# Splitting the Vector engine's share of the held gate/up weight low-part cuts into two pieces spread over consecutive tiles of the second-norm loop

A Trainium2 kernel in raw Bass, reviewed for correctness before it was run.

## The reference

~~~python
import numpy as np
import jax
import jax.numpy as jnp
def _softmax(x, axis=-1):
    return jax.nn.softmax(x, axis=axis)
def _gelu(x):
    return jax.nn.gelu(x, approximate=True)
def _silu(x):
    return jax.nn.silu(x)
def _sigmoid(x):
    return jax.nn.sigmoid(x)
def _layernorm(x, axis=-1, eps=1e-05):
    m = jnp.mean(x, axis=axis, keepdims=True)
    v = jnp.var(x, axis=axis, keepdims=True)
    return (x - m) / jnp.sqrt(v + eps)
def _scatter_add(tgt, idx, src, axis=0):
    return tgt.at[idx].add(src)
def _segment_sum(src, seg, n):
    return jax.ops.segment_sum(src, seg, n)
kernel_name = 'mk_xattn_ffn_d1_seqx_r4_061976'
def setup_inputs(seed: int=0):
    np.random.seed(seed)
    _w = jnp.asarray
    def _rec_inputs():
        import jax
        import jax.numpy as jnp
        _rk = jax.random.key(seed)
        x = 7.22e-05 + 1 * jax.random.normal(jax.random.fold_in(_rk, 1), (8, 256, 512), jnp.float32)
        _lenS = 256 - jax.random.randint(jax.random.fold_in(_rk, 7), (8,), 0, max(1, 256 // 4) + 1, jnp.int32)
        _lenS2 = 256 - jax.random.randint(jax.random.fold_in(_rk, 8), (8,), 0, max(1, 256 // 4) + 1, jnp.int32)
        _ctx_2048P = jax.random.normal(jax.random.fold_in(_rk, 11), (8, 16, 512), jnp.float32)
        _ctx_2048c = jax.random.dirichlet(jax.random.fold_in(_rk, 511), 0.3 * jnp.ones((16,), jnp.float32), (8, 256))
        _ctx_2048t = jnp.einsum('bsk,bkd->bsd', _ctx_2048c, _ctx_2048P)
        _ctx_2048t = _ctx_2048t * jax.lax.rsqrt(jnp.mean(jnp.square(_ctx_2048t)) + 1e-12) * 0.953939
        ctx_2048 = 4.13588e-05 + 0.999923 * (_ctx_2048t + 0.3 * jax.random.normal(jax.random.fold_in(_rk, 611), (8, 256, 512), jnp.float32))
        return (x, ctx_2048)
    x, ctx_2048 = _rec_inputs()
    def _L0_xattn_setup():
        import jax, jax.numpy as jnp
        import numpy as np
        import math
        EMBED = 512
        HEADS = 32
        GROUPS = 8
        GROUP_HEADS = HEADS // GROUPS
        HEAD_DIM = EMBED // HEADS
        B, S = (4, 256)
        key = jax.random.key(seed)
        ks = jax.random.split(key, 8)
        sc = 0.02
        return {'q': jax.random.normal(ks[0], (B, S, EMBED), jnp.float32), 'k': jax.random.normal(ks[1], (B, S, EMBED), jnp.float32), 'v': jax.random.normal(ks[2], (B, S, EMBED), jnp.float32), 'Wq': jax.random.normal(ks[3], (EMBED, EMBED), jnp.float32) * sc, 'Wk': jax.random.normal(ks[4], (GROUPS * HEAD_DIM, EMBED), jnp.float32) * sc, 'Wv': jax.random.normal(ks[5], (GROUPS * HEAD_DIM, EMBED), jnp.float32) * sc, 'Wfc': jax.random.normal(ks[6], (EMBED, EMBED), jnp.float32) * sc, 'bfc': jnp.zeros((EMBED,), jnp.float32)}
    _L0_xattn_all = _L0_xattn_setup()
    _L0_xattn_in = {k: v for k, v in _L0_xattn_all.items() if k in ('Wq', 'Wk', 'Wv', 'Wfc', 'bfc')}
    del _L0_xattn_all
    def _L0_ffn_setup():
        import jax, jax.numpy as jnp
        import numpy as np
        N_EXPERTS = 8
        TOP_K = 2
        N_GROUP = 4
        TOPK_GROUP = 2
        ROUTED_SCALE = 1.0
        def _group_limited_topk(scores):
            T, N = scores.shape
            E = N // N_GROUP
            group_scores = scores.reshape(T, N_GROUP, E).max(axis=-1)
            _, gidx = jax.lax.top_k(group_scores, TOPK_GROUP)
            gmask = jax.nn.one_hot(gidx, N_GROUP, dtype=scores.dtype).sum(1)
            smask = jnp.repeat(gmask, E, axis=1)
            masked = jnp.where(smask > 0, scores, jnp.zeros((), scores.dtype))
            topk_w, topk_i = jax.lax.top_k(masked, TOP_K)
            return (topk_w, topk_i)
        key = jax.random.key(seed)
        ks = jax.random.split(key, 8)
        B, S, H, F, FS, N = (2, 256, 512, 352, 704, N_EXPERTS)
        std = jnp.float32(0.02)
        return {'hidden_states': jax.random.normal(ks[0], (B, S, H), jnp.float32), 'gate_weight': jax.random.normal(ks[1], (N, H), jnp.float32) * std, 'gate_w': jax.random.normal(ks[2], (N, F, H), jnp.float32) * std, 'up_w': jax.random.normal(ks[3], (N, F, H), jnp.float32) * std, 'down_w': jax.random.normal(ks[4], (N, H, F), jnp.float32) * std, 'sh_gate_w': jax.random.normal(ks[5], (FS, H), jnp.float32) * std, 'sh_up_w': jax.random.normal(ks[6], (FS, H), jnp.float32) * std, 'sh_down_w': jax.random.normal(ks[7], (H, FS), jnp.float32) * std}
    _L0_ffn_all = _L0_ffn_setup()
    _L0_ffn_in = {k: v for k, v in _L0_ffn_all.items() if k in ('gate_weight', 'gate_w', 'up_w', 'down_w', 'sh_gate_w', 'sh_up_w', 'sh_down_w')}
    del _L0_ffn_all
    return {'x': x, 'ctx_2048': ctx_2048, 'L0_xattn_Wq': _L0_xattn_in['Wq'], 'L0_xattn_Wk': _L0_xattn_in['Wk'], 'L0_xattn_Wv': _L0_xattn_in['Wv'], 'L0_xattn_Wfc': _L0_xattn_in['Wfc'], 'L0_xattn_bfc': _L0_xattn_in['bfc'], 'L0_ffn_gate_weight': _L0_ffn_in['gate_weight'], 'L0_ffn_gate_w': _L0_ffn_in['gate_w'], 'L0_ffn_up_w': _L0_ffn_in['up_w'], 'L0_ffn_down_w': _L0_ffn_in['down_w'], 'L0_ffn_sh_gate_w': _L0_ffn_in['sh_gate_w'], 'L0_ffn_sh_up_w': _L0_ffn_in['sh_up_w'], 'L0_ffn_sh_down_w': _L0_ffn_in['sh_down_w']}
def reference(x, ctx_2048, L0_xattn_Wq, L0_xattn_Wk, L0_xattn_Wv, L0_xattn_Wfc, L0_xattn_bfc, L0_ffn_gate_weight, L0_ffn_gate_w, L0_ffn_up_w, L0_ffn_down_w, L0_ffn_sh_gate_w, L0_ffn_sh_up_w, L0_ffn_sh_down_w):
    import jax
    import jax.numpy as jnp
    def _L0_xattn_ref(q, k, v, Wq, Wk, Wv, Wfc, bfc):
        import jax, jax.numpy as jnp
        import numpy as np
        import math
        EMBED = 512
        HEADS = 32
        GROUPS = 8
        GROUP_HEADS = HEADS // GROUPS
        HEAD_DIM = EMBED // HEADS
        B, S = (4, 256)
        N, S_, _ = q.shape
        qh = (q @ Wq.T).reshape(N, S_, HEADS, HEAD_DIM).transpose(0, 2, 1, 3)
        kh = (k @ Wk.T).reshape(N, S_, GROUPS, HEAD_DIM).transpose(0, 2, 1, 3)
        vh = (v @ Wv.T).reshape(N, S_, GROUPS, HEAD_DIM).transpose(0, 2, 1, 3)
        kh = jnp.repeat(kh, GROUP_HEADS, axis=1)
        vh = jnp.repeat(vh, GROUP_HEADS, axis=1)
        score = jnp.einsum('bhqd,bhkd->bhqk', qh, kh) / math.sqrt(HEAD_DIM)
        attn = jax.nn.softmax(score, axis=-1)
        out = jnp.einsum('bhqk,bhkd->bhqd', attn, vh)
        out = out.transpose(0, 2, 1, 3).reshape(N, S_, EMBED)
        return out @ Wfc.T + bfc
    def _L0_ffn_ref(hidden_states, gate_weight, gate_w, up_w, down_w, sh_gate_w, sh_up_w, sh_down_w):
        import jax, jax.numpy as jnp
        import numpy as np
        N_EXPERTS = 8
        TOP_K = 2
        N_GROUP = 4
        TOPK_GROUP = 2
        ROUTED_SCALE = 1.0
        def _group_limited_topk(scores):
            T, N = scores.shape
            E = N // N_GROUP
            group_scores = scores.reshape(T, N_GROUP, E).max(axis=-1)
            _, gidx = jax.lax.top_k(group_scores, TOPK_GROUP)
            gmask = jax.nn.one_hot(gidx, N_GROUP, dtype=scores.dtype).sum(1)
            smask = jnp.repeat(gmask, E, axis=1)
            masked = jnp.where(smask > 0, scores, jnp.zeros((), scores.dtype))
            topk_w, topk_i = jax.lax.top_k(masked, TOP_K)
            return (topk_w, topk_i)
        B, S, H = hidden_states.shape
        h = hidden_states.reshape(-1, H)
        logits = h.astype(jnp.float32) @ gate_weight.astype(jnp.float32).T
        scores = jax.nn.softmax(logits, axis=-1)
        topk_w, topk_i = _group_limited_topk(scores)
        topk_w = (topk_w * ROUTED_SCALE).astype(h.dtype)
        wmat = (jax.nn.one_hot(topk_i, N_EXPERTS, dtype=topk_w.dtype) * topk_w[..., None]).sum(axis=1)
        g = jnp.einsum('th,nfh->ntf', h, gate_w)
        u = jnp.einsum('th,nfh->ntf', h, up_w)
        e = jnp.einsum('ntf,nhf->nth', jax.nn.silu(g) * u, down_w)
        routed = jnp.einsum('nth,tn->th', e, wmat)
        sg = h @ sh_gate_w.T
        su = h @ sh_up_w.T
        shared = jax.nn.silu(sg) * su @ sh_down_w.T
        return (routed + shared).reshape(B, S, H)
    x = x + _L0_xattn_ref(_layernorm(x, axis=-1), ctx_2048, ctx_2048, L0_xattn_Wq, L0_xattn_Wk, L0_xattn_Wv, L0_xattn_Wfc, L0_xattn_bfc)
    x = x + _L0_ffn_ref(_layernorm(x, axis=-1), L0_ffn_gate_weight, L0_ffn_gate_w, L0_ffn_up_w, L0_ffn_down_w, L0_ffn_sh_gate_w, L0_ffn_sh_up_w, L0_ffn_sh_down_w)
    return x
_drawn_inputs = setup_inputs
def setup_inputs(seed=0):
    import zlib
    import numpy as np
    out = dict(_drawn_inputs(seed))
    spreads = {'L0_xattn_bfc': (0.0, 0.1)}
    factors = {'L0_xattn_Wq': 7.54,
     'L0_xattn_Wk': 7.594,
     'L0_ffn_gate_weight': 5.648,
     'L0_ffn_gate_w': 4.899,
     'L0_ffn_up_w': 4.799,
     'L0_ffn_down_w': 4.803,
     'L0_ffn_sh_gate_w': 4.299,
     'L0_ffn_sh_up_w': 4.216,
     'L0_ffn_sh_down_w': 4.208}
    for name, (base, spread) in spreads.items():
        noise = np.random.default_rng([zlib.crc32(name.encode()), seed]).standard_normal(out[name].shape)
        drawn = base * np.exp(spread * noise) if base else spread * noise
        out[name] = jnp.asarray(drawn.astype(out[name].dtype))
    for name, factor in factors.items():
        out[name] = (out[name] * factor).astype(out[name].dtype)
    return out
~~~

## The kernel before

This version passed the check below.

Parts that the change does not touch are left out, as marked.

~~~python
from contextlib import ExitStack
import concourse.bass as bass
from concourse import mybir
F32 = mybir.dt.float32
BF16 = mybir.dt.bfloat16
I32 = mybir.dt.int32
F16 = mybir.dt.float16
ALU = mybir.AluOpType
ACT = mybir.ActivationFunctionType
AX = mybir.AxisListType
P = 128
D = 512
KD = D // P
BATCH, SEQ = 8, 256
T = BATCH * SEQ
TILES = T // P
HEADS, GROUPS, HD = 32, 8, 16
HPG = HEADS // GROUPS
SCALE = HD ** -0.5
EPS = 1e-5
NE, F = 8, 352
SH = 2
FT = [(0, 128), (128, 128), (256, 96)]
GU_W = KD * 2 * F
HALF = GU_W // 2
CUTS = 2 * (NE + SH)
X_SCALE = 1024.0
TOP_EXP = 14
NF = len(FT)
FP = NF * P
DN_W = NF * D
ROOT_BITS = float(0x5F3759DF + (15 << 23))
SINGLES = 2 * T // P - NE // 2
SLOTS = SINGLES + NE
OWN = P // 2
LIN = SINGLES * P
OWN0 = LIN + NE * OWN
BLOCKS, BT = 4, 512
TPB = BT // P
KQ = 1 + KD
PARTS_Q = (0, 0, 1)
PARTS_K = (0, 1, 0)
STACK = len(PARTS_Q) * HD
ROWS = STACK + 2
SIDES, SIDE = 2, P // 2
MG, HH, UB = 2, 2, BT // SEQ
UG = MG * UB
UNITS = BLOCKS * KD
NM = 2 * SIDES * MG * HH * UB
XT_BANKS = (6, 7, 1, 2)
Q_BANKS = ((1, 2, 3, 4),) * 3 + ((2, 3, 4, 2),)
ONE = 2.0 ** 15
Q_CUT = 2.0 ** -20
K_TOP = 11
FILLS = 4
VW = 32
FREE = 16
HELD = 5
CUTS_P2 = CUTS - 2 * HELD
EARLY = TILES // 2
CUT_W = 8
DN_TOPS = NE + SH + 1
PA, PB, PC = SH * EARLY, SLOTS, SH * (TILES - EARLY)
def build(nc, x, ctxT, wqT, wkvT, wfcT, bfc, gwT, wgu, wdn, out):
    def dram(name, shape, dt=F32):
        return nc.dram_tensor(name, shape, dt, kind="Internal").ap()
# ... lines 67 to 79 left out
    with ExitStack() as ctx:
        def sb(name, shape, dt=F32):
            return ctx.enter_context(nc.sbuf_tensor("sb_" + name, shape, dt))
        def sem(name):
            return ctx.enter_context(nc.semaphore(name))
        psum = ctx.enter_context(nc.psum_tensor("psum", [P, 8 * 512], F32))
# ... lines 86 to 95 left out
        RING = (0, 1, 2, 3, 4, 0, 1, 3, 2, 0)
        RING_AFTER = {5: 0, 6: 1, 7: 3, 8: 2, 9: 5}
# ... lines 98 to 146 left out
        stage_p3 = [words(KV_0 + s * HALF, HALF) for s in range(2)] + [words(DN0 + DN_W, HALF)]
        assert KV_0 + 2 * HALF <= P3_0
        at = P3_0
        wfc_sb = words(at, KD * D).rearrange("p (k n) -> p k n", k=KD)
# ... lines 151 to 186 left out
        w_inv_i = sb("w_inv_i", [P, NE + SH], I32)
        w_scale, w_inv = w_scale_i[:].bitcast(F32), w_inv_i[:].bitcast(F32)
        inv_slot = sb("inv_slot", [P, SLOTS + 1, 2])
        inv_now = sb("inv_now", [P, 2, 2])
# ... lines 191 to 213 left out
        WQ = BLOCKS
# ... lines 215 to 217 left out
        MXT = 2 * P
# ... lines 219 to 314 left out
        gu_ld = [sem(f"gu_ld{s}") for s in range(3)]
        gu_first, gu_scaled, gu_cut, gu_cut_v = sem("gu_first"), sem("gu_scaled"), sem("gu_cut"), sem("gu_cut_v")
        ln16_done, xt_first, x_cut_high = sem("ln16_done"), sem("xt_first"), sem("x_cut_high")
        soft_in, soft_exp, sel_done, pre_ready, slots_done, offs_done = (
# ... lines 319 to 324 left out
        SX_SEEN = MAX_SEEN + 16 * EARLY // 2
# ... lines 326 to 337 left out
        GU_BANKS = [(0, 1), (2, 3)]
        Y_BANKS = [4, 5]
        last_hT = [bank[6 + a].bitcast(F16)[:, 0:FP].rearrange("p (j t) -> p j t", j=NF) for a in range(2)]
        XT_BANK, FIRST_ROWS = 7, 4
        TOTAL = PA + PB + PC
        last_y = [bank[b] for b in GU_BANKS[TOTAL % 2]]
        LAST_PAR = (TOTAL - 1) % 2
        SUM_FIRST = 2
        EARLY_AT = {(1, 1): (0,), (2, 1): (1,), (3, 0): (2,), (4, 0): (3, 4), (5, 0): (5,), (6, 0): (6, 7)}
# ... lines 347 to 356 left out
        def _(sp):
# ... lines 358 to 371 left out
            def load_half(h):
                if h >= 4:
                    sp.wait_ge(half_max_done, h - 3)
                sp.dma_start(max_stage[h % 4], wgu[h // 2, :, h % 2 * HALF:(h % 2 + 1) * HALF]).then_inc(max_ld[h % 4], 16)
            load_ctx(0)
            for s in range(2):
# ... lines 378 to 517 left out
                sp.wait_ge(ota_ready, t + 1)
                sp.wait_ge(lnt_stored[t % 2], FREE + 16)
                sp.dma_start(first_xT[t % 2], xnT_dram[t % 2]).then_inc(sx_ld[t % 2], 16)
                store_xn2(t, t % 2)
            def h_rows(w):
                s = w % 2
                sp.wait_ge(h_cut, w + 1)
                if w >= 2:
                    sp.wait_ge(dn_done, w - 1)
                sp.dma_start(hT[s][:].rearrange("p a j t -> p (a j) t"), h_sb[s][:].bitcast(F16),
                             transpose=True).then_inc(hT_ld[s], 16)
            store_lnT(TILES - 2, 0)
            h_rows(0)
            store_lnT(TILES - 1, 1)
            for s in range(2):
                sp.wait_ge(lnt_stored[s], FREE + 16 * TILES // 2)
                sp.wait_ge(x2_stored[s], FREE + 16 * TILES // 2)
                sp.wait_ge(xn2_stored[s], FREE + 16 * TILES // 2)
            def load_shared(t, s):
                sp.dma_start(xT[s], tile_of(xnT_dram, t)).then_inc(sx_ld[s], 16)
            def load_res_x2(t, s):
                sp.dma_start(tok_in[s], tile_of(x2_dram, t)).then_inc(x2_ld[s], 16)
            def store_base(t, s):
                sp.wait_ge(y_evac, 2 * t + 2)
                sp.dma_start(tile_of(x2_dram, t), tok_in[s]).then_inc(base_st[s], 16)
            for t in range(2):
                load_shared(t + 2, t)
            for w in range(B0):
                t, c = w // 2, w % 2
                if c == 1 and 2 <= t < EARLY - 2:
                    sp.wait_ge(u_ready, w + 1)
                    load_shared(t + 2, t % 2)
                if w >= 4 and c == 0:
                    store_base(t - 2, t % 2)
                if w > 0:
                    h_rows(w)
                if w == 1:
                    for s in range(2):
                        load_res_x2(s, s)
                    sp.wait_ge(dn_cut, SH)
                if w == 2:
                    sp.wait_ge(gu_cut, CUTS - HELD)
                    sp.wait_ge(gu_cut_v, HELD)
                    sp.wait_ge(fc_ready, TILES)
                    sp.wait_ge(xb_done, TILES)
                if w == 6:
                    sp.wait_ge(u_ready, 4)
                if 1 <= w < 8:
                    load_down(w - 1)
                if w == 2 * (EARLY - 3) + 1:
                    sp.wait_ge(table_ready, 1)
                    load_down(NE - 1)
                if w >= 5 and c == 1 and t < EARLY:
                    sp.wait_ge(base_st[t % 2], 16 * ((t - 2) // 2 + 1))
                    load_res_x2(t, t % 2)
            def load_late(m, s):
                sp.dma_start(late_xT[s], tile_of(xnT_dram, m + EARLY)).then_inc(lx_ld[s], 16)
            def store_slots(n, s):
                sp.wait_ge(y_evac, B0 + 1 + n)
                sp.dma_start(tile_of(slot_y_tiles, n), mid[s]).then_inc(y_st[s], 16)
            def load_res(t, q):
                sp.dma_start(res_out[q], tile_of(x2_dram, t)).then_inc(cx2_ld[q % 4], 16)
            def store_out(t, q):
                sp.dma_start(tile_of(out_tiles, t), gather_2[q]).then_inc(out_st[q % 4], 16)
            def slot_rows(m, s):
                sp.wait_ge(xt_ready, m + 1)
                sp.wait_ge(u_ready, B0 + m - 1)
                sp.dma_start(xT[s].rearrange("p (k t) -> p k t", t=P), x16[s], transpose=True).then_inc(sx_ld[s], 16)
            def load_pair(m, side):
                if m < EARLY:
                    load_res(m + side * EARLY, 2 * m + side)
            for w in range(B0, C0):
                if w == B0:
                    store_base(EARLY - 2, 0)
                h_rows(w)
                if w == B0 + 1:
                    store_base(EARLY - 1, 1)
                if w >= B0 + 2:
                    store_slots(w - B0 - 2, w % 2)
                m = w - B0 + 3
                if FIRST_ROWS <= m < SLOTS:
                    slot_rows(m, m % 2)
                if w == C0 - 8:
                    sp.wait_ge(dn_cut, SH + NE)
                    for s in range(2):
# ... lines 603 to 647 left out
        def _(pool):
# ... lines 649 to 676 left out
            for n in range(2, BLOCKS):
                pool.wait_ge(ln_scales, n - 1)
                for a in range(TPB):
                    nc.gpsimd.tensor_scalar(x_in[n % 3][:, a, :], x_in[n % 3][:, a, :], mvs[n % 2][:, a, 0:1],
                                            rstds[n % 2][:, a:a + 1], ALU.subtract, ALU.mult).then_inc(ln_pool, 1)
            cut_order = list(range(2 * HELD, CUTS)) + list(range(2 * HELD))
            def load_cut(c):
                h = cut_order[c]
                nc.gpsimd.dma_start(stage_p2[c % 2], wgu[h // 2, :, h % 2 * HALF:(h % 2 + 1) * HALF]).then_inc(gu_ld[c % 2], 16)
            def load_held(h):
                nc.gpsimd.dma_start(stage_p3[h % 3], wgu[h // 2, :, h % 2 * HALF:(h % 2 + 1) * HALF]).then_inc(gu_ld[h % 3], 16)
            def scaled_weights(c):
                return stage_p2[c % 2] if c < CUTS_P2 else stage_p3[(c - CUTS_P2) % 3], w_scale[:, cut_order[c] // 2:cut_order[c] // 2 + 1]
            def scale_weights(c):
                stage, scale = scaled_weights(c)
                pool.wait_ge(gu_first, c + 1)
                nc.gpsimd.tensor_tensor(stage, stage, scale.broadcast_to([P, HALF]), ALU.mult).then_inc(gu_scaled, 1)
            def pool_cuts(c):
                return c + 1 if c < CUTS_P2 else CUTS_P2 + (c - CUTS_P2) // 2 + 1
            def second_part(c):
                stage, _ = scaled_weights(c)
                high, low = cut_place(cut_order[c])
                pool.wait_ge(gu_scaled, pool_cuts(c))
                nc.gpsimd.tensor_tensor(low, stage, high, ALU.subtract).then_inc(gu_cut, 1)
                pool.wait_ge(gu_cut, pool_cuts(c))
            def cut_weights(c):
                stage, scale = scaled_weights(c)
                high, _ = cut_place(cut_order[c])
                pool.wait_ge(gu_ld[c % 2], 16 * (c // 2 + 1))
                nc.gpsimd.tensor_tensor(high, stage, scale.broadcast_to([P, HALF]), ALU.mult).then_inc(gu_first, 1)
                scale_weights(c)
                second_part(c)
                if c + 2 < CUTS_P2:
                    load_cut(c + 2)
# ... lines 711 to 736 left out
            def dn_second(e, count, pieces):
# ... lines 738 to 743 left out
                for j, raw in enumerate(pieces):
                    part = nc.gpsimd.tensor_tensor(dn_place(e, 1)[:, j * n:(j + 1) * n], raw,
                                                   dn_place(e, 0)[:, j * n:(j + 1) * n], ALU.subtract)
                part.then_inc(dn_cut, 1)
            pool.wait_ge(attn_done, UNITS * UG)
# ... lines 749 to 751 left out
            for c in range(CUTS_P2, CUTS):
                h = c - CUTS_P2
                if h % 2 == 0:
                    scale_weights(c)
                    second_part(c)
                else:
                    pool.wait_ge(gu_cut_v, h // 2 + 1)
                if h + 3 < 2 * HELD:
                    load_held(h + 3)
            for c in range(SH):
# ... lines 762 to 791 left out
        def _(act):
# ... lines 793 to 821 left out
            def wq_first(m):
                cols = slice(m * P, (m + 1) * P)
                nc.scalar.activation(wq16[:, 0, :, cols], wq_sb[:, :, cols], ACT.Copy,
                                     scale=kq_scale[:, WQ:WQ + 1]).then_inc(wq_high, 1)
# ... lines 826 to 836 left out
            SQUARES = ((1, 1, 1, 1, 1), (2, 2, 0, 1, 0), (2, 1, 1, 1, 0), (2, 1, 1, 1, 0))
# ... lines 838 to 923 left out
            def first_part(h):
                act.wait_ge(gu_ld[h % 3], (16 * CUTS_P2 // 2 if h % 3 < 2 else 0) + h // 3 * 16 + 16)
                nc.scalar.activation(cut_place(h)[0], stage_p3[h % 3], ACT.Copy,
                                     scale=w_scale[:, h // 2:h // 2 + 1]).then_inc(gu_first, 1)
            for t in range(2, TILES):
                lnt_out(t - 2, t % 2, t // 2 - 1)
# ... lines 930 to 932 left out
                if t >= 3:
                    gate_out(t - 3, (t - 3) % 2)
                if t - 2 < 2 * HELD:
                    first_part(t - 2)
                if t == 2:
                    act.wait_ge(scale_done, 2)
                if 2 * HELD + 2 <= t < 2 * HELD + 2 + SH:
                    e = NE + t - 2 * HELD - 2
                    dn_first(e, [dn_raw(e % 3)])
                ln2_out(t, t % 2)
# ... lines 943 to 1014 left out
        def _(pe):
# ... lines 1016 to 1202 left out
            LAST = UNITS * UG - 1
# ... lines 1204 to 1352 left out
                nc.tensor.matmul(bank[XT_BANK][:, P:2 * P], ones[:], flat, start=True, stop=True).then_inc(pre_ready, 1)
            def fill_table():
                pe.wait_ge(hot_ready, 1)
                for n in range(2 * TILES):
                    mm = nc.tensor.matmul(bank[XT_BANK][:, 2 * P:2 * P + SLOTS], lane_hot[:, n, :],
                                          block_tok[n // TILES][:, n % TILES, :], start=(n == 0), stop=(n == 2 * TILES - 1))
                mm.then_inc(table_ready, 1)
            def early_tile(t, s, n, first=None, second=None, between=None):
                early_up(t, s, n, 0)
                if first is not None:
                    first()
                early_down(t - 1, 0)
                if between is not None:
                    between()
                early_up(t, s, n, 1)
                if second is not None:
                    second()
                early_down(t - 1, 1)
            early_tile(2, 0, 1, between=count_tokens)
            early_tile(3, 1, 1)
            early_tile(4, 0, 2)
            early_tile(5, 1, 2, between=fill_table)
            early_tile(EARLY - 2, 0, EARLY // 2 - 1)
            def slot_transpose(m, s, n):
                pe.wait_ge(slot_ld[s], n * 16 + 16)
                if not (isinstance(m, int) and m == 0):
                    pe.wait_ge(xt_evac, m)
                for k in range(KD):
                    tr = nc.tensor.transpose(bank[XT_BANK][:, k * P:(k + 1) * P], slot_in[s][:, k * P:(k + 1) * P],
                                             ident[:])
                tr.then_inc(xt_ready, 1)
            def slot_up(m, s, n=None):
                pe.wait_ge(xt_evac, m + 1)
                if n is not None:
                    pe.wait_ge(sx_ld[s], n * 16 + (16 + SX_SEEN))
                gate_up(m + B0, s, xT[s], routed_gu(m), own_gu(m - SINGLES) if isinstance(m, int) and m >= SINGLES else None)
            def slot_down(m, s, n):
                down(m + B0, s, n + B0 // 2, routed_dn(m), own_dn(m - SINGLES) if isinstance(m, int) and m >= SINGLES else None)
            early_tile(EARLY - 1, 1, EARLY // 2 - 1, first=lambda: slot_transpose(0, 0, 0),
                       second=lambda: slot_transpose(1, 1, 0))
            pe.wait_ge(offs_done, 1)
            pe.wait_ge(gu_cut, CUTS - HELD)
            pe.wait_ge(gu_cut_v, HELD)
            slot_up(0, 0)
            early_down(EARLY - 1, 0)
            slot_transpose(2, 0, 1)
            slot_up(1, 1)
            early_down(EARLY - 1, 1)
            pe.wait_ge(dn_cut, SH + NE)
            slot_transpose(3, 1, 1)
            slot_up(2, 0)
            slot_down(0, 0, 0)
            slot_up(3, 1)
            slot_down(1, 1, 0)
            assert SLOTS % 2 == 0 and SINGLES % 2 == 0
            with pe.Fori(0, (SINGLES - FIRST_ROWS) // 2) as i:
                for r in range(2):
                    slot_up(i * 2 + (4 + r), r, i)
                    slot_down(i * 2 + (2 + r), r, i + 1)
            for m in range(SINGLES, SLOTS):
                slot_up(m, m % 2, (m - FIRST_ROWS) // 2)
                slot_down(m - 2, m % 2, (m - 2) // 2)
            def late_up(m, s, n, c):
                if c == 0:
                    pe.wait_ge(lx_ld[s], n * 16 + (16 + LX_SEEN[s]))
                gate_up(m * 2 + (C0 + c), (C0 + c) % 2, late_xT[s], shared_gu(c))
            def late_down(m, c):
                down(m * 2 + (C0 + c), (C0 + c) % 2, m + (C0 + c) // 2, shared_dn(c))
            late_up(0, 0, 0, 0)
            slot_down(SLOTS - 2, 0, (SLOTS - 2) // 2)
            late_up(0, 0, 0, 1)
            slot_down(SLOTS - 1, 1, (SLOTS - 1) // 2)
            late_up(1, 1, 0, 0)
            late_down(0, 0)
            late_up(1, 1, 0, 1)
            late_down(0, 1)
            with pe.Fori(1, (TILES - EARLY) // 2) as i:
                for r in range(2):
                    m = i * 2 + r
                    late_up(m, r, i, 0)
                    late_down(m - 1, 0)
                    late_up(m, r, i, 1)
                    late_down(m - 1, 1)
            def last_transposes():
                pe.wait_ge(h_cut, TOTAL)
# ... lines 1438 to 1453 left out
            for half in range(2):
                here = slice(half * D // 2, (half + 1) * D // 2)
                for j in range(NF):
                    for n, (hp, wp) in enumerate(((0, 0), (0, 1), (1, 0))):
                        mm = nc.tensor.matmul(last_y[half][:, 0:D // 2], hT[LAST_PAR][:, hp, j, :], shared_dn(1)(wp, j)[:, here],
                                              start=(j == 0 and n == 0), stop=(j == NF - 1 and n == 2))
                mm.then_inc(dn_done, 1)
        @block.vector
        def _(dve):
# ... lines 1463 to 1489 left out
            def norm_block(n):
# ... lines 1491 to 1505 left out
                for a in range(TPB):
                    nc.vector.tensor_scalar(x_in[s][:, a, :], x_in[s][:, a, :], mean_var[:, a, 0:1], scale[:, a:a + 1],
                                            ALU.subtract, ALU.mult).then_inc(ln_done, 1)
            def reduce(v, par, j, qt, banks=(0, 2)):
                dve.wait_ge(max_ready, v * (2 * UG) + (2 * j + qt + 1))
# ... lines 1511 to 1524 left out
            def top_scale(i, c, at):
                col = slice(c, c + 1)
                dve.wait_ge(kq_tt, i + 1)
                nc.vector.tensor_scalar(kq_top[:, col], at[:, P:P + 1], 2.0 ** -100, None, ALU.max).then_inc(kq_read, 1)
# ... lines 1529 to 1535 left out
                nc.vector.tensor_scalar(kq_scale_i[:, col], kq_exp[:, col], -1.0, float((2 * 127 + top) << 23), ALU.mult, ALU.add)
                link(nc.vector.tensor_scalar(kq_inv_i[:, col], kq_exp[:, col], float(top << 23), None, ALU.subtract))
                nc.vector.engine_nop().then_inc(kq_scaled, 1)
            def exp_factor(n):
                link(nc.vector.tensor_scalar(exp_scale[:, n:n + 1], kq_inv[:, n:n + 1], kq_inv[:, WQ:WQ + 1],
                                             SCALE / X_SCALE / Q_CUT, ALU.mult, ALU.mult))
            def cut_rest(n, l):
                par = (KQ * n + l) % 3
                dve.wait_ge(part1, n * KQ + l + 1)
                nc.vector.scalar_tensor_tensor(parts[par][:, 1, :], bank[Q_BANKS[n][l - 1] if l else 0], kq_scale[:, n:n + 1] if l == 0 else Q_CUT,
                                               parts[par][:, 0, :], ALU.mult, ALU.subtract).then_inc(rest_done, 1)
            def xT_rest(n, a):
                dve.wait_ge(xT_high, n * TPB + a + 1)
                here = slice(a * P, (a + 1) * P)
                nc.vector.scalar_tensor_tensor(xnT[n % 2][:, 1, :, here], bank[XT_BANKS[a]].rearrange("p (k t) -> p k t", k=KD),
                                               X_SCALE, xnT[n % 2][:, 0, :, here], ALU.mult, ALU.subtract).then_inc(xT_free, 1)
            def neg_max_part(v, par, at=7):
                dve.wait_ge(mxt_ready, v + 1)
# ... lines 1554 to 1558 left out
                nc.vector.scalar_tensor_tensor(nm[par][:, 1, :], bank[at][0:NM, MXT:MXT + P], -1.0 / ONE, nm[par][:, 0, :],
                                               ALU.mult, ALU.subtract).then_inc(nm_done, 1)
            def wq_rest(m):
                cols = slice(m * P, (m + 1) * P)
                dve.wait_ge(wq_high, m + 1)
                nc.vector.scalar_tensor_tensor(wq16[:, 1, :, cols], wq_sb[:, :, cols], kq_scale[:, WQ:WQ + 1],
                                               wq16[:, 0, :, cols], ALU.mult, ALU.subtract).then_inc(wq_low, 1)
            norm_block(0)
            for n in range(BLOCKS):
# ... lines 1568 to 1631 left out
            def expert_scales():
# ... lines 1633 to 1637 left out
                nc.vector.tensor_scalar(w_inv_i[:], w_exp[:], float((TOP_EXP + 10) << 23), None,
                                        ALU.subtract).then_inc(scale_done, 1)
            for G in range(UNITS * UG):
                u, j = G // UG, G % UG
# ... lines 1642 to 1670 left out
            def cut_rows(t, s):
                dve.wait_ge(lnt_evac, t + 1)
                nc.vector.scalar_tensor_tensor(ln16[s][:, D:2 * D], bank[4 + s], X_SCALE, ln16[s][:, 0:D],
                                               ALU.mult, ALU.subtract).then_inc(ln16_done, 1)
            def residual_norm(t, s, n):
                link = chain(t * LN2_STEPS + links)
                dve.wait_ge(fc_ready, t + 1)
                if isinstance(t, int) and t < 2:
                    dve.wait_ge(xb_done, TILES - 1 + t)
                else:
                    dve.wait_ge(r_ld[s], n * 16)
                dve.wait_ge(x2_stored[s], n * 16 + FREE)
                if not (isinstance(t, int) and t < 2):
                    dve.wait_ge(ln2_done, t - 1)
                residual = xb_sb[s] if isinstance(t, int) and t < 2 else res_in[s]
                nc.vector.tensor_tensor(x2_sb[s], bank[2 + s][:], residual, ALU.add).then_inc(x2_done, 1)
                dve.wait_ge(x2_done, t + 1)
                link(nc.vector.bn_stats(stats[:, 0, :], x2_sb[s]))
                link(nc.vector.bn_aggr(mv[:, s, :], stats[:, 0, :]))
                nc.vector.tensor_scalar(var_e[:, 0:1], mv[:, s, 1:2], EPS, None, ALU.add).then_inc(var_done, 1)
                if not (isinstance(t, int) and t < 2):
                    cut_rows(t - 2, s)
                dve.wait_ge(std_done, t + (BLOCKS + 1))
                newton(link, 1, rstd[:, s:s + 1])
                nc.vector.tensor_scalar(ln2_shift[:, s:s + 1], mv[:, s, 0:1], rstd[:, s:s + 1], -1.0,
                                        ALU.mult, ALU.mult).then_inc(ln2_factors, 1)
            def down_scales(link):
                dve.wait_ge(w_max_tt, 2)
                link(nc.vector.tensor_scalar(dn_max[:], bank[5][:, P:P + DN_TOPS], 2.0 ** -100, None, ALU.max))
                link(nc.vector.tensor_scalar(dn_exp[:], dn_max[:].bitcast(I32), 0x7F800000, None, ALU.bitwise_and))
                nc.vector.tensor_scalar(dn_scale_i[:], dn_exp[:], -1.0, float((2 * 127 + TOP_EXP) << 23), ALU.mult, ALU.add)
                nc.vector.tensor_scalar(dn_inv_i[:], dn_exp[:], float(TOP_EXP << 23), None,
                                        ALU.subtract).then_inc(scale_done, 1)
            def gate_halves():
                g = slice(NE + SH, DN_TOPS)
                dve.wait_ge(scale_done, 2)
                nc.vector.tensor_scalar(dn_inv_i[:, g], dn_inv_i[:, g], float(10 << 23), None, ALU.subtract).then_inc(scale_done, 1)
                nc.vector.tensor_scalar(gw16[:, :, 0, :], gw_sb[:], dn_scale[:, g], None, ALU.mult).then_inc(scale_done, 1)
                dve.wait_ge(scale_done, 4)
                nc.vector.scalar_tensor_tensor(gw16[:, :, 1, :], gw_sb[:], dn_scale[:, g], gw16[:, :, 0, :],
                                               ALU.mult, ALU.subtract).then_inc(scale_done, 1)
            residual_norm(0, 0, 0)
            dve.wait_ge(w_max_t, 2)
            nc.vector.tensor_reduce(dn_max_all[:], bank[5][0:DN_TOPS, 0:P], AX.X, ALU.max).then_inc(w_max_b0, 1)
            dve.wait_ge(w_max_b0, 2)
            nc.vector.tensor_copy(w_max_rows, dn_max_all[:].broadcast_to([DN_TOPS, P])).then_inc(w_max_b, 1)
            residual_norm(1, 1, 0)
            link = chain(links + 2 * LN2_STEPS)
            down_scales(link)
            links += link.count[0]
            def second_part(h):
                dve.wait_ge(gu_first, CUTS_P2 + h + 1)
                high, low = cut_place(h)
                nc.vector.scalar_tensor_tensor(low, stage_p3[h % 3], w_scale[:, h // 2:h // 2 + 1], high,
                                               ALU.mult, ALU.subtract).then_inc(gu_cut_v, 1)
            for t in range(2, TILES):
                residual_norm(t, t % 2, t // 2)
                if t == 2:
                    gate_halves()
                if t % 2 == 1 and t < 2 * HELD + 2:
                    second_part(t - 2)
            cut_rows(TILES - 2, 0)
            link = route_link = chain(links + LN2_STEPS * TILES)
            def bc(ap, axis, n):
                shape = list(ap.shape)
                return ap.unsqueeze(axis).broadcast_to(shape[:axis] + [n] + shape[axis:])
            def hidden(w, par, inv):
                dve.wait_ge(u_ready, w + 1)
                dve.wait_ge(sil_done, w + 1)
                up = two_parts(bank[GU_BANKS[par][1]])
                nc.vector.scalar_tensor_tensor(up, up, inv, silu_out[par], ALU.mult, ALU.mult).then_inc(h_raw, 1)
            def hidden_factor(w, par):
                dve.wait_ge(h_square, w + 1)
                nc.vector.tensor_scalar(h_scale_i[:, par:par + 1], h_sum[:, par:par + 1].bitcast(I32), -0.5, ROOT_BITS,
                                        ALU.mult, ALU.add).then_inc(h_factor, 1)
                dve.wait_ge(h_factor, w + 1)
                nc.vector.reciprocal(h_root[:, par:par + 1], h_scale[:, par:par + 1]).then_inc(h_rooted, 1)
            def hidden_low(w, par):
                dve.wait_ge(h_high, w + 1)
                nc.vector.scalar_tensor_tensor(h16[par][:, 1, 0:F], bank[GU_BANKS[par][1]][:, 0:F], h_scale[:, par:par + 1],
                                               h16[par][:, 0, 0:F], ALU.mult, ALU.subtract).then_inc(h_cut, 1)
            def down_factor(w, par, inv, col, summed=None):
                dve.wait_ge(h_rooted, w + 1)
                if summed is not None:
                    dve.wait_ge(y_evac, summed)
                nc.vector.tensor_scalar(y_scale[:, col:col + 1], h_root[:, par:par + 1], inv, None, ALU.mult).then_inc(y_factor, 1)
            def add_down(w, par, col, to):
                dve.wait_ge(dn_done, w + 1)
                dve.wait_ge(y_factor, w + 1)
                nc.vector.scalar_tensor_tensor(to, bank[Y_BANKS[par]][:], y_scale[:, col:col + 1], to,
                                               ALU.mult, ALU.add).then_inc(y_evac, 1)
            def shared_dn_inv(c):
                return dn_inv[:, NE + c:NE + c + 1]
            def softmax_in():
                dve.wait_ge(gate_evac, TILES)
                link(nc.vector.tensor_tensor(logits, logits, score, ALU.add))
                link(nc.vector.tensor_reduce(t_tile[:, 0, :], logits, AX.X, ALU.max))
                nc.vector.tensor_tensor(score, logits, bc(t_tile[:, 0, :], 2, NE), ALU.subtract).then_inc(soft_in, 1)
            def softmax_out():
                dve.wait_ge(soft_exp, 1)
                link(nc.vector.tensor_reduce(t_tile[:, 1, :], score, AX.X, ALU.add))
                link(nc.vector.reciprocal(t_tile[:, 2, :], t_tile[:, 1, :]))
                link(nc.vector.tensor_tensor(score, score, bc(t_tile[:, 2, :], 2, NE), ALU.mult))
            GR = NE // 2
# ... lines 1775 to 1820 left out
            def expert_parts(src):
                more, bits = whole[:, 0:NE], whole[:, NE:3 * NE]
                link(nc.vector.tensor_scalar(more, src[:, TILES - 1, :], 1.0, 0.0, ALU.subtract, ALU.max))
                nc.vector.tensor_scalar(bits[:, 0:NE], more, T - P, None, ALU.bitwise_and)
                link(nc.vector.tensor_scalar(bits[:, NE:2 * NE], more, OWN, None, ALU.bitwise_and))
                link(nc.vector.tensor_copy(cnt[:, 0:2, :], bits.rearrange("p (c e) -> p c e", c=2)))
            def expert_starts():
# ... lines 1828 to 1835 left out
                nc.vector.tensor_scalar(odd_row, pairs_to[:, NE - 1:NE], float(LIN), None, ALU.max)
                link(nc.vector.tensor_tensor(start, cnt[:, a:a + 2, :], cnt[:, 0:2, :], ALU.subtract))
                nc.vector.scalar_tensor_tensor(to_pairs, start[:, 0, :], float(OWN), own_row, ALU.subtract, ALU.subtract)
                nc.vector.scalar_tensor_tensor(to_odd, start[:, 1, :], odd_row, pairs_to, ALU.add, ALU.subtract)
                nc.vector.tensor_scalar(cnt[:, 0, :], cnt[:, 0, :], float(OWN), None, ALU.add)
                link(nc.vector.tensor_scalar(cnt[:, 1, :], odds_to, odd_row, None, ALU.add))
                return pairs_to, cnt[:, 1, :]
            def place(src, tot, pre):
                past_own = cmp_a[:, 0:P].rearrange("p (t e) -> p t e", e=NE)
                past_pairs = cmp_a[:, P:2 * P].rearrange("p (t e) -> p t e", e=NE)
                link(nc.vector.tensor_tensor(pos, src[:], tot, ALU.subtract))
                link(nc.vector.tensor_tensor(pos, pos, pre, ALU.add))
                nc.vector.scalar_tensor_tensor(past_own, pos, float(OWN), bc(to_pairs, 1, TILES), ALU.is_ge, ALU.mult)
# ... lines 1849 to 1854 left out
            def place_pairs():
                nc.vector.tensor_reduce(t_tile[:, 0, :], pos, AX.X, ALU.max)
                link(nc.vector.tensor_reduce(t_tile[:, 1, :], pos, AX.X, ALU.add))
                link(nc.vector.tensor_tensor(t_tile[:, 2, :], t_tile[:, 1, :], t_tile[:, 0, :], ALU.subtract))
                link(nc.vector.tensor_tensor(run_a[:], pos, bc(t_tile[:, 0, :], 2, NE), ALU.is_equal))
            def place_rows():
                both = t_tile[:, 0:3:2, :]
                mixed, which = whole[:, 0:2 * TILES], whole[:, 2 * TILES:4 * TILES]
                link(nc.vector.tensor_scalar(mixed.rearrange("p (c t) -> p c t", c=2), both, float(LIN), 0.0, ALU.subtract, ALU.max))
                link(nc.vector.tensor_scalar(which, mixed, (NE - 1) * OWN, None, ALU.bitwise_and))
                link(nc.vector.tensor_scalar(mixed, mixed, NE * OWN, None, ALU.bitwise_and))
# ... lines 1866 to 1897 left out
            def token_weights():
                link(nc.vector.tensor_tensor(run_a[:], run_a[:], wsel[:], ALU.mult))
                nc.vector.tensor_reduce(w1[:], run_a[:], AX.X, ALU.add)
                link(nc.vector.tensor_tensor(run_b[:], wsel[:], run_a[:], ALU.subtract))
                link(nc.vector.tensor_reduce(w2[:], run_b[:], AX.X, ALU.add))
            def slot_lanes():
# ... lines 1904 to 1908 left out
                block3 = slot_block.rearrange("p (c t) -> p c t", c=2)
                link(nc.vector.tensor_tensor(block3, both, lane, ALU.subtract))
                link(nc.vector.tensor_scalar(slot_block, slot_block, 1.0 / P, None, ALU.mult))
                dve.wait_ge(iotas, 2)
# ... lines 1913 to 1926 left out
            def dn_second(e, pieces):
                dve.wait_ge(dn_high, SH + e + 1)
                n = DN_W // len(pieces)
                for j, raw in enumerate(pieces):
                    part = nc.vector.scalar_tensor_tensor(dn_place(e, 1)[:, j * n:(j + 1) * n], raw, dn_scale[:, e:e + 1],
                                                          dn_place(e, 0)[:, j * n:(j + 1) * n], ALU.mult, ALU.subtract)
                part.then_inc(dn_cut, 1)
            def early_sum(w):
# ... lines 1935 to 2015 left out
            def slot_evac(m, s):
# ... lines 2017 to 2020 left out
                nc.vector.scalar_tensor_tensor(xT[s][:, D:2 * D], bank[XT_BANK][:], X_SCALE, xT[s][:, 0:D],
                                               ALU.mult, ALU.subtract)
                nc.vector.tensor_copy(inv_now[:, s:s + 1, :], inv_slot[:, bass.ds(m, 1), :]).then_inc(xt_evac, 1)
            def slot_result(m, s, n):
# ... lines 2025 to 2050 left out
            def x_low(m, s):
                dve.wait_ge(x_cut_high, m + (1 - FIRST_ROWS))
                nc.vector.scalar_tensor_tensor(x16[s][:, D:2 * D], slot_in[s], X_SCALE, x16[s][:, 0:D],
                                               ALU.mult, ALU.subtract).then_inc(xt_ready, 1)
            slot_evac(2, 0)
            slot_unit(1, 1)
# ... lines 2057 to 2215 left out
def kernel(x, ctx_2048, L0_xattn_Wq, L0_xattn_Wk, L0_xattn_Wv, L0_xattn_Wfc, L0_xattn_bfc, L0_ffn_gate_weight,
# ... lines 2217 to 2225 left out
    args = [nc.dram_tensor(k, v.shape, mybir.dt.from_np(v.dtype), kind="ExternalInput").ap() for k, v in arrays.items()]
    out = nc.dram_tensor("out", (T, D), F32, kind="ExternalOutput").ap()
# ... lines 2228 to 2231 left out
~~~

## The change

Ten held halves of the gate/up weights are cut into fp16 high and low parts during the residual and second-norm phase; Pool makes the low part of the even halves and the Vector engine that of the odd ones. The change replaces the single full-width Vector instruction on odd tiles with two half-width pieces, one per tile from tile 3 to tile 12. This evens out the Vector load per tile and shortens the time for which one long instruction delays the norm chain. `gu_cut_v` now counts pieces, so the SP and TensorE waits for the finished cuts rise from `HELD` to `2 * HELD`.

~~~diff
--- before.py
+++ after.py
@@ -556,9 +556,9 @@
                         load_res_x2(s, s)
                     sp.wait_ge(dn_cut, SH)
                 if w == 2:
                     sp.wait_ge(gu_cut, CUTS - HELD)
-                    sp.wait_ge(gu_cut_v, HELD)
+                    sp.wait_ge(gu_cut_v, 2 * HELD)
                     sp.wait_ge(fc_ready, TILES)
                     sp.wait_ge(xb_done, TILES)
                 if w == 6:
                     sp.wait_ge(u_ready, 4)
@@ -1391,9 +1391,9 @@
             early_tile(EARLY - 1, 1, EARLY // 2 - 1, first=lambda: slot_transpose(0, 0, 0),
                        second=lambda: slot_transpose(1, 1, 0))
             pe.wait_ge(offs_done, 1)
             pe.wait_ge(gu_cut, CUTS - HELD)
-            pe.wait_ge(gu_cut_v, HELD)
+            pe.wait_ge(gu_cut_v, 2 * HELD)
             slot_up(0, 0)
             early_down(EARLY - 1, 0)
             slot_transpose(2, 0, 1)
             slot_up(1, 1)
@@ -1717,19 +1717,21 @@
             residual_norm(1, 1, 0)
             link = chain(links + 2 * LN2_STEPS)
             down_scales(link)
             links += link.count[0]
-            def second_part(h):
+            def second_piece(h, n):
                 dve.wait_ge(gu_first, CUTS_P2 + h + 1)
                 high, low = cut_place(h)
-                nc.vector.scalar_tensor_tensor(low, stage_p3[h % 3], w_scale[:, h // 2:h // 2 + 1], high,
-                                               ALU.mult, ALU.subtract).then_inc(gu_cut_v, 1)
+                here = slice(n * HALF // 2, (n + 1) * HALF // 2)
+                nc.vector.scalar_tensor_tensor(low[:, here], stage_p3[h % 3][:, here], w_scale[:, h // 2:h // 2 + 1],
+                                               high[:, here], ALU.mult, ALU.subtract).then_inc(gu_cut_v, 1)
             for t in range(2, TILES):
                 residual_norm(t, t % 2, t // 2)
                 if t == 2:
                     gate_halves()
-                if t % 2 == 1 and t < 2 * HELD + 2:
-                    second_part(t - 2)
+                if 3 <= t < 2 * HELD + 3:
+                    h = t - 2 - (t + 1) % 2
+                    second_piece(h, (t + 1) % 2)
             cut_rows(TILES - 2, 0)
             link = route_link = chain(links + LN2_STEPS * TILES)
             def bc(ap, axis, n):
                 shape = list(ap.shape)
~~~

## The check

The check is the build for the chip, then a run in the instruction-level simulator with its race detector on. The run must end, and the outputs must be finite and agree with the reference within bounds. The ways it can end:

A. it passes
B. a data race: two accesses to the same memory (SBUF, PSUM or DRAM) that nothing orders, a PSUM bank conflict among them
C. a semaphore race: a wait that different increments can meet, or an increment or clear that is not ordered with a wait and can change what the wait sees
D. deadlock or hang: instructions wait on each other for ever, whether the build finds the cycle, the simulator stops, or the run times out
E. NaN or inf turns up in an output or on the way
F. wrong values: finite, but they differ from the reference by more than the check allows
G. a read of memory that was never written or still holds another tile's data, or an access out of bounds
H. the build refuses the kernel: no space, an operand or instruction that the hardware rules do not allow, or a check of the builder such as low-precision accumulation
I. the chip stops the program with an error

## The review, before the run

**Piece schedule.** `HELD` is 5. With `3 <= t < 13` and `h = t - 2 - (t + 1) % 2`, t=3 gives (h=1, n=0), t=4 gives (1,1), t=5 gives (3,0), and so on to t=12 with (9,1). Every odd half gets both pieces, in order, and `TILES` is 16, so the loop reaches them all. `gu_cut_v` ends at 10.

**Slices.** `HALF` is 1408, so the pieces are columns 0:704 and 704:1408. Low, stage and high are cut alike, the operation is elementwise, and the scale column is unchanged. Alignment and numerics are safe.

**Piece against the high part.** Both pieces wait for `gu_first >= CUTS_P2 + h + 1`, which ACT raises after `first_part(h)`. This is safe.

**Final consumers.** SP at `w == 2` and TensorE before `slot_up(0, 0)` wait for `2 * HELD` = 10, the true total. `gu_cut` still totals 10 + 5 = 15 = `CUTS - HELD`. No wait became unreachable, so no deadlock is visible.

**Reuse of the staging buffers (least trusted).** `stage_p3` has three slots, and `load_held(h + 3)` refills the slot of half h. For odd h, Pool's only guard is `pool.wait_ge(gu_cut_v, h // 2 + 1)`. That line is unchanged and still counts one increment per half. With two increments per half it needs `h + 1`.

- h=1: Pool waits for 1 and needs 2. The value 1 means only `second_piece(1, 0)` at t=3 is done. Pool then issues `load_held(4)` into `stage_p3[1]`. `second_piece(1, 1)` reads columns 704:1408 of that slot only after `residual_norm(4, ...)`.
- h=3: Pool waits for 2 and needs 4. The value 2 is reached by `second_piece(1, 1)`, so nothing of half 3 need have been read by the Vector engine. Nothing shown orders ACT's `first_part(3)` at t=5 before the refill either. `load_held(6)` overwrites `stage_p3[0]`.
- h=5: Pool waits for 3 and needs 6. The value 3 comes from `second_piece(3, 0)`, and `load_held(8)` overwrites `stage_p3[2]`, which holds half 5.
- h=7 and h=9 issue no load, because `h + 3 < 2 * HELD` is false.

**Other orderings that could close it.** Between h=1 and `load_held(4)` Pool does nothing but that wait. Its work on h=0 waits only for `gu_first` of half 0. At h=2 it waits for `gu_first` of half 2, raised by ACT at t=4, which says nothing about half 3. The DMA does not wait for the Vector engine; as the Trainium skill's DMA page states, a semaphore wait happens on the issuing sequencer before dispatch. Nothing visible orders the DMA write against the Vector read.

**Timing.** The skill's GPSIMD page gives 4497 ns for a two-input fp32 op of 2048 elements. Two Pool passes over 1408 elements therefore take about 6 µs, roughly one or two tiles. Pool can reach the h=3 load near t=5, while `second_piece(3, 1)` runs at t=6. The overlap is plausible in time as well as in ordering.

**Secondary effects.** At h=3, `load_held(6)` also raises `gu_ld[0]` without proof that ACT has consumed `load_held(3)`. That could read as a semaphore race. Stale or newer weights in the low part would also give wrong values. Both are less immediate than the unordered access to `stage_p3[1]` at h=1, where `load_held(1)` is known to have landed and been consumed by ACT.

**Even halves.** Pool scales and subtracts them itself and waits for its own `gu_cut` before refilling. These are unchanged and safe.

Chances: A 3%, B 88%, C 4%, D 1%, E 0.5%, F 2.5%, G 0.5%, H 0.4%, I 0.1%.

Forecast: B.

## The result

The version failed with a data race.

~~~text
RaceCondition: Single-core race (core 0)
READ(sb_weights) without proper synchronization with prior op WRITE(sb_weights) that updates gu_ld1 to 112, but this READ only waited on gu_ld1 >= 96. The prior op is SDMA packets on SWDGE queue 0 (qPoolDynamic) engines 0,1,2,3,4,5,6,7,8,9,10,11,12,13,14,15 (#44 on engine 0).
Prior Instruction I-1359 :  PL DMACopy wait:S[gu_cut_v]>=1 out=[dt.float32@sb_weights_set+28544:[[43520, 128], [1, 1408]]] in=[dt.float32@in_wgu_set+720896:[[2816, 128], [1, 1408]]] queue=qPoolDynamic mode=Copy oob_is_err=True cce_op=AluOpType.bypass single_packet=False ant_dge_precooked=False  update:S[gu_ld1]+=16
Current Instruction I-10888 : DVE TensorScalarPtr wait:S[gu_first]>=12 out=[dt.float16@sb_weights_set+4928:[[87040, 128], [1, 704]]] in=[dt.float32@sb_weights_set+29248:[[43520, 128], [1, 704]], dt.float32@sb_w_scale_i_set:[[10, 128], [1, 1]], dt.float16@sb_weights_set+2112:[[87040, 128], [1, 704]]] op0=AluOpType.mult reverse0=False op1=AluOpType.subtract reverse1=False apply_transpose=False is_tensor_scalar_addr=False is_scalar_tensor_tensor=True is_tensor_tensor_scan=False negate_second_output=False  update:S[gu_cut_v]++1
~~~

## The repair

A later version passed the same check. Against the failing version:

~~~diff
--- before.py
+++ after.py
@@ -749,19 +749,19 @@
             pool.wait_ge(dn_max_done, NE + SH)
             for h in range(3):
                 load_held(h)
             for c in range(CUTS_P2, CUTS):
                 h = c - CUTS_P2
                 if h % 2 == 0:
                     scale_weights(c)
                     second_part(c)
                 else:
-                    pool.wait_ge(gu_cut_v, h // 2 + 1)
+                    pool.wait_ge(gu_cut_v, h + 1)
                 if h + 3 < 2 * HELD:
                     load_held(h + 3)
             for c in range(SH):
                 dn_second(NE + c, c + 1, [dn_raw((NE + c) % 3)])
             pool.wait_ge(pre_ready, 1)
             nc.gpsimd.iota(lane_iota, [[1, P]], base=0, channel_multiplier=0,
                            allow_small_or_imprecise_dtypes=True).then_inc(iotas, 1)
             nc.gpsimd.iota(tok_id, [[P, TILES]], base=0, channel_multiplier=1,
                            allow_small_or_imprecise_dtypes=True).then_inc(iotas, 1)
~~~

## Why

**What changed in the counting.** Before the change, the Vector engine made the low part of an odd held half in one instruction, which raised `gu_cut_v` once. Pool's wait before refilling the staging slot, `pool.wait_ge(gu_cut_v, h // 2 + 1)`, matched that: 1, 2, 3, 4, 5 for h = 1, 3, 5, 7, 9.

The change raises `gu_cut_v` once per piece, so half h is finished only at h + 1: 2, 4, 6, 8, 10. The two final waits, on SP and on TensorE, were raised to `2 * HELD`. Pool's wait was not.

**How the message comes about.** `CUTS` is 2 * (8 + 2) = 20 and `CUTS_P2` is 10.

- The ten earlier cuts put five loads of 16 on `gu_ld[1]`, which makes 80. `load_held(1)` makes it 96 and `load_held(4)`, whose `h % 3` is also 1, makes it 112.
- The prior instruction carries `wait:S[gu_cut_v]>=1` and reads `in_wgu_set+720896`. That offset is 2 * 128 * 2816, the first half of entry 2 of `wgu`, so it is `load_held(4)`, issued on Pool's trip h = 1.
- The current instruction waits for `S[gu_first]>=12`, which is `CUTS_P2 + h + 1` for h = 1. It reads at 29248, and 29248 - 28544 = 704, so it is the second piece, `second_piece(1, 1)`, run at t = 4.

The first piece, at t = 3, brings `gu_cut_v` to 1. Pool then issues the refill of all 1408 columns of `stage_p3[1]`. The Vector engine reads columns 704 to 1407 of that slot only after `residual_norm(4, ...)`.

The read has `gu_ld1 >= 96` behind it, through ACT's wait in `first_part(1)` (80 + 16). Nothing ties it to the write that ends at 112.

The message is worded as if the read should have waited longer. Waiting for 112 would be wrong, because the read wants the old data. The missing order is that the refill must wait for the read.

**The repair.** It changes one line, to `pool.wait_ge(gu_cut_v, h + 1)`. On trip h = 1 Pool now waits for 2, which only `second_piece(1, 1)` can bring. For h = 3 it waits for 4 and for h = 5 for 6.

The pieces run in order on one engine and are the only increments of `gu_cut_v` in the printed code, so the value h + 1 means that both pieces of half h have completed. Each piece also waits for `gu_first`, so ACT's read of the slot is covered too. This cures the race, and the version passed the check.

On trips 7 and 9 no load follows, so there the new value protects no held refill. The repair leaves the slices, the piece schedule and the `2 * HELD` waits of the failing version as they were.

**What the evidence does not settle.** The run reports only the h = 1 pair. By the same arithmetic h = 3 and h = 5 are unguarded as well, and worse: the values 2 and 3 come from `second_piece(1, 1)` and `second_piece(3, 0)`. That no other ordering saves those two is not run. Nor does the message say whether the read would have returned wrong numbers.

## On a chip

Yes, it could do harm: if the refill lands before the piece has read, the upper half of the low part of half 1 is computed from another expert's weights (entry 2 of `wgu` instead of entry 0), and the result is wrong with no error raised. This rests on the code and on the Trainium skill's "Trainium Architecture — The Big Picture", which says that engines run in parallel and synchronize only through semaphores; whether the timing does this on a chip is not run.

## The review in hindsight

The review was right, and named the very pair the tool reported: `load_held(4)` into `stage_p3[1]` against `second_piece(1, 1)`. The deciding step was to look past the two consumers that the diff had updated to the third waiter on `gu_cut_v`, Pool's unchanged `pool.wait_ge(gu_cut_v, h // 2 + 1)`, and to ask what the value 1 now proves. It then checked whether Pool's other waits could order the refill by accident, and found none.

One weak spot is the timing paragraph. The figure of "roughly one or two tiles" has no measured tile time behind it. The forecast did not need it, since the missing order alone makes the race.

## What to carry to other kernels

When one instruction that raises a semaphore is split into several, list every wait on that semaphore and recompute each. Waits inside loops that free a buffer count as much as the final waits for the total. For each wait, name the increment that first satisfies it and check that every read that this wait is meant to cover, of the buffer about to be refilled, is made by the instruction that raises that increment or is ordered to finish before it. When the checker says that a read did not wait for a later write, ask which data the read wants: the missing order may belong in front of the write.
